# A change to a kernel

A Trainium2 kernel in Tile for eight cores. Each change is traced through the code before it is run; then its result is given, and at the end why.

## The reference

~~~python
import numpy as np
import jax
import jax.numpy as jnp
def _softmax(x, axis=-1):
    return jax.nn.softmax(x, axis=axis)
def _gelu(x):
    return jax.nn.gelu(x, approximate=True)
def _silu(x):
    return jax.nn.silu(x)
def _sigmoid(x):
    return jax.nn.sigmoid(x)
def _layernorm(x, axis=-1, eps=1e-05):
    m = jnp.mean(x, axis=axis, keepdims=True)
    v = jnp.var(x, axis=axis, keepdims=True)
    return (x - m) / jnp.sqrt(v + eps)
def _scatter_add(tgt, idx, src, axis=0):
    return tgt.at[idx].add(src)
def _segment_sum(src, seg, n):
    return jax.ops.segment_sum(src, seg, n)
kernel_name = 'mk_adj_resnorm_d1_adj_r2_546442'
def setup_float32(seed: int=0):
    np.random.seed(seed)
    _w = jnp.asarray
    def _rec_inputs():
        import jax
        import jax.numpy as jnp
        _gk = jax.random.key(0)
        x = 7.22e-05 + 1 * jax.random.normal(jax.random.fold_in(_gk, 1), (16, 512, 256), jnp.float32)
        _w = (1.0 + jnp.arange(512, dtype=jnp.float32)) ** (-0.5)
        _w = _w / _w.mean()
        _pij = jnp.clip(0.0078125 * _w[:, None] * _w[None, :], 0.0, 1.0)
        _a = jax.random.uniform(jax.random.fold_in(_gk, 2), (512, 512)) < _pij
        _a = jnp.logical_or(_a, jnp.swapaxes(_a, -1, -2))
        _a = jnp.logical_or(_a, jnp.eye(512, dtype=bool))
        _af = _a.astype(jnp.float32)
        _af = _af * jax.random.uniform(jax.random.fold_in(_gk, 3), (512, 512), jnp.float32, 0.05, 0.00390622)
        adj = _af
        return (x, adj)
    x, adj = _rec_inputs()
    def _L0_gnn_setup():
        import jax, jax.numpy as jnp
        import numpy as np
        B, N, D, T = (64, 128, 256, 3)
        def _lin(v, W, b):
            return jnp.einsum('...i,oi->...o', v, W) + b
        key = jax.random.key(0)
        ks = jax.random.split(key, 12)
        s2 = 1.0 / np.sqrt(2 * D)
        s1 = 1.0 / np.sqrt(D)
        return {'x': jax.random.normal(ks[0], (B, N, D), jnp.float32), 'in_mat': jax.random.uniform(ks[1], (N, N), jnp.float32) / N, 'out_mat': jax.random.uniform(ks[2], (N, N), jnp.float32) / N, 'w3_w': jax.random.normal(ks[3], (D, 2 * D), jnp.float32) * s2, 'w3_b': jnp.zeros((D,), jnp.float32), 'u3_w': jax.random.normal(ks[4], (D, D), jnp.float32) * s1, 'u3_b': jnp.zeros((D,), jnp.float32), 'w4_w': jax.random.normal(ks[5], (D, 2 * D), jnp.float32) * s2, 'w4_b': jnp.zeros((D,), jnp.float32), 'w5_w': jax.random.normal(ks[6], (D, 2 * D), jnp.float32) * s2, 'w5_b': jnp.zeros((D,), jnp.float32), 'u5_w': jax.random.normal(ks[7], (D, D), jnp.float32) * s1, 'u5_b': jnp.zeros((D,), jnp.float32)}
    _L0_gnn_all = _L0_gnn_setup()
    _L0_gnn_in = {k: v for k, v in _L0_gnn_all.items() if k in ('w3_w', 'w3_b', 'u3_w', 'u3_b', 'w4_w', 'w4_b', 'w5_w', 'w5_b', 'u5_w', 'u5_b')}
    del _L0_gnn_all
    return {'x': x, 'adj': adj, 'L0_gnn_w3_w': _L0_gnn_in['w3_w'], 'L0_gnn_w3_b': _L0_gnn_in['w3_b'], 'L0_gnn_u3_w': _L0_gnn_in['u3_w'], 'L0_gnn_u3_b': _L0_gnn_in['u3_b'], 'L0_gnn_w4_w': _L0_gnn_in['w4_w'], 'L0_gnn_w4_b': _L0_gnn_in['w4_b'], 'L0_gnn_w5_w': _L0_gnn_in['w5_w'], 'L0_gnn_w5_b': _L0_gnn_in['w5_b'], 'L0_gnn_u5_w': _L0_gnn_in['u5_w'], 'L0_gnn_u5_b': _L0_gnn_in['u5_b']}
def reference_float32(x, adj, L0_gnn_w3_w, L0_gnn_w3_b, L0_gnn_u3_w, L0_gnn_u3_b, L0_gnn_w4_w, L0_gnn_w4_b, L0_gnn_w5_w, L0_gnn_w5_b, L0_gnn_u5_w, L0_gnn_u5_b):
    import jax
    import jax.numpy as jnp
    def _L0_gnn_ref(x, in_mat, out_mat, w3_w, w3_b, u3_w, u3_b, w4_w, w4_b, w5_w, w5_b, u5_w, u5_b):
        import jax, jax.numpy as jnp
        import numpy as np
        B, N, D, T = (64, 128, 256, 3)
        def _lin(v, W, b):
            return jnp.einsum('...i,oi->...o', v, W) + b
        h = x
        for _ in range(T):
            a_in = jnp.einsum('nm,bmd->bnd', in_mat, h)
            a_out = jnp.einsum('nm,bmd->bnd', out_mat, h)
            av = jnp.concatenate([a_in, a_out], axis=-1)
            z = jax.nn.sigmoid(_lin(av, w3_w, w3_b) + _lin(h, u3_w, u3_b))
            r = jax.nn.sigmoid(_lin(av, w4_w, w4_b) + _lin(h, u3_w, u3_b))
            hv = jnp.tanh(_lin(av, w5_w, w5_b) + _lin(r * h, u5_w, u5_b))
            h = (1.0 - z) * h + z * hv
        return h
    x = _layernorm(x + _L0_gnn_ref(x, adj, adj, L0_gnn_w3_w, L0_gnn_w3_b, L0_gnn_u3_w, L0_gnn_u3_b, L0_gnn_w4_w, L0_gnn_w4_b, L0_gnn_w5_w, L0_gnn_w5_b, L0_gnn_u5_w, L0_gnn_u5_b), axis=-1)
    return x
_drawn_inputs = setup_float32
def setup_float32(seed=0):
    import zlib
    import numpy as np
    out = dict(_drawn_inputs(seed))
    spreads = {'L0_gnn_w3_b': (0.0, 0.46),
     'L0_gnn_u3_b': (0.0, 0.406),
     'L0_gnn_w4_b': (0.0, 0.8),
     'L0_gnn_w5_b': (0.0, 0.1),
     'L0_gnn_u5_b': (0.0, 0.1)}
    factors = {'L0_gnn_w3_w': 2.889, 'L0_gnn_w4_w': 7.03}
    for name, (base, spread) in spreads.items():
        noise = np.random.default_rng([zlib.crc32(name.encode()), seed]).standard_normal(out[name].shape)
        drawn = base * np.exp(spread * noise) if base else spread * noise
        out[name] = jnp.asarray(drawn.astype(out[name].dtype))
    for name, factor in factors.items():
        out[name] = (out[name] * factor).astype(out[name].dtype)
    return out
def setup_inputs():
    return {k: jnp.asarray(v).astype(jnp.bfloat16) for k, v in setup_float32(0).items()}
def reference(**inputs):
    out = reference_float32(**{k: v.astype(jnp.float32) for k, v in inputs.items()})
    return jax.tree.map(lambda v: v.astype(jnp.bfloat16), out)
~~~

## The kernel

This version passes the check below.

~~~python
from concourse import bass, mybir
from concourse.masks import make_identity
from concourse.replica_groups import get_cc_xor_peer_info
BF = mybir.dt.bfloat16
F32 = mybir.dt.float32
I32 = mybir.dt.int32
ACT = mybir.ActivationFunctionType
ALU = mybir.AluOpType
EPS = 1e-5
T = 3
GROUPS = [list(range(8))]
PIECES = [(b, t) for b in range(2) for t in range(4)]
NEAR_FAR = (2, 4, 5, 6, 7)
ARRIVALS = [(ci, lo, hi) for ci in range(8) for lo, hi in ([(1, 3), (4, 7)] if ci in NEAR_FAR else [(1, 7)])]
def input_shard_spec():
    return {"x": (("core_a", "core_b", "hbm"), None, None)}
def kernel(tc, ins, outs):
    nc = tc.nc
    out = outs[0]
    x, adj = ins["x"], ins["adj"]
    with (
        tc.sbuf_pool(name="c", bufs=1) as c,
        tc.sbuf_pool(name="w", bufs=2) as w,
        tc.sbuf_pool(name="s", bufs=4) as s,
        tc.psum_pool(name="pa", bufs=2) as pa,
        tc.psum_pool(name="pr", bufs=2) as pr,
        tc.psum_pool(name="pv", bufs=2) as pv,
        tc.psum_pool(name="pt", bufs=2) as pt,
        tc.manual_schedule(engines={mybir.EngineType.PE, mybir.EngineType.DVE, mybir.EngineType.Activation, mybir.EngineType.Pool}),
    ):
        xt = [c.tile([128, 4, 256], BF, name=f"x{b}") for b in range(2)]
        xv = [x[b].rearrange("(t p) d -> p t d", t=4) for b in range(2)]
        adj_sb = c.tile([128, 4, 512], BF, name="adj_sb")
        adjv = adj.rearrange("(t p) m -> p t m", t=4)
        adjT = c.tile([128, 4, 512], BF, name="adjT")
        xT = [c.tile([128, 2, 512], BF, name=f"xT{b}") for b in range(2)]
        rawT = {n: c.tile([128, 4, 256], BF, name=f"raw_{n}") for n in ("w4", "w5")}
        raw_w3 = c.tile([128, 2, 512], BF, name="raw_w3")
        WT = {n: c.tile([128, 2, 256], BF, name=f"{n}T") for n in ("u3", "w4", "w5", "d", "u5")}
        def wT(dst, n):
            nc.sync.dma_start_transpose(out=dst[:], in_=ins[f"L0_gnn_{n}_w"][:, :])
        nc.sync.dma_start(out=adj_sb[:, 0:1, :], in_=adjv[:, 0:1, :])
        nc.scalar.dma_start(out=adj_sb[:, 1:2, :], in_=adjv[:, 1:2, :])
        nc.sync.dma_start(out=adj_sb[:, 2:3, :], in_=adjv[:, 2:3, :])
        nc.scalar.dma_start(out=adj_sb[:, 3:4, :], in_=adjv[:, 3:4, :])
        dummy = c.tile([128, 512], BF, name="dummy")
        nc.vector.memset(dummy[:], 0.0)
        warm = s.tile([128, 1], F32, name="warm")
        nc.scalar.activation(warm[:], dummy[:, 0:1], ACT.Sigmoid)
        nc.sync.dma_start(out=xt[0][:], in_=xv[0])
        nc.sync.dma_start_transpose(out=xT[0][:], in_=x[0, :, :])
        wT(WT["u3"], "u3")
        wT(rawT["w4"], "w4")
        wT(rawT["w5"], "w5")
        wT(WT["u5"], "u5")
        nc.sync.dma_start(out=xt[1][:], in_=xv[1])
        nc.sync.dma_start_transpose(out=xT[1][:], in_=x[1, :, :])
        ident = c.tile([128, 128], BF, name="ident")
        make_identity(nc, ident[:])
        brows = c.tile([128, 128], BF, name="brows")
        nc.gpsimd.memset(brows[:], 0.0)
        for i, n in enumerate(("w3", "u3", "w4", "w5", "u5")):
            nc.gpsimd.dma_start(out=brows[2 * i:2 * i + 2, :], in_=ins[f"L0_gnn_{n}_b"].rearrange("(o p) -> o p", p=128))
        nc.gpsimd.dma_start(out=raw_w3[:], in_=ins["L0_gnn_w3_w"].rearrange("(o p) k -> p o k", p=128))
        nident = c.tile([128, 128], BF, name="nident")
        nc.gpsimd.tensor_scalar(nident[:], ident[:], -1.0, None, ALU.mult)
        zero = c.tile([128, 1], F32, name="zero")
        nc.gpsimd.memset(zero[:], 0.0)
        mhalf = c.tile([128, 2], F32, name="mhalf")
        nc.gpsimd.memset(mhalf[:], -0.5)
        bias = c.tile([128, 3, 2], F32, name="bias")
        bcol = c.tile([128, 5, 2], F32, name="bcol")
        def bias_cols():
            ps = pt.tile([128, 128], BF, name="ps_t")
            nc.tensor.transpose(ps[:], brows[:], ident[:])
            nc.vector.tensor_copy(bcol[:], ps[:, 0:10].rearrange("p (i o) -> p i o", o=2))
            for i, (a, b) in enumerate(((0, 1), (2, 1), (3, 4))):
                nc.gpsimd.tensor_add(bias[:, i, :], bcol[:, a, :], bcol[:, b, :])
        brow = c.tile([128, 256], BF, name="brow")
        nc.gpsimd.memset(brow[:], 0.0)
        for i, n in enumerate(("w5", "u5")):
            nc.sync.dma_start(out=brow[i:i + 1, :], in_=ins[f"L0_gnn_{n}_b"].rearrange("(a d) -> a d", a=1))
        ones = c.tile([128, 128], BF, name="ones")
        nc.gpsimd.memset(ones[:], 1.0)
        recv = [c.tile([128, 8, 256], BF, name=f"recv{i}") for i in range(len(PIECES))]
        ybf = [t[:, 0, :] for t in recv]
        stats9 = [c.tile([128, 9], F32, name=f"stats{i}") for i in range(len(PIECES))]
        for n in (512, 512, 512, 512, 256):
            ps = pv.tile([128, n], F32, name="ps_v")
            nc.tensor.matmul(ps[:], dummy[:, 0:128], dummy[:, 0:n], start=True, stop=True)
        def evac(o, i, eng):
            if eng == "v":
                nc.vector.tensor_copy(o, i)
            else:
                nc.scalar.copy(o, i)
        for t in range(4):
            ps = (pt if t % 2 else pa).tile([128, 4, 128], BF, name="ps_t" if t % 2 else "ps_a")
            for k in range(4):
                nc.tensor.transpose(ps[:, k, :], adj_sb[:, t, k * 128:(k + 1) * 128], ident[:])
            evac(adjT[:, :, t * 128:(t + 1) * 128], ps[:], "vavv"[t])
        s_w3 = c.tile([128, 2, 256], BF, name="s_w3")
        hT = [xT[0], xT[1]]
        htok = [xt[0], xt[1]]
        def mm(ps, W, src, o, start=False, stop=False):
            for k in range(2):
                nc.tensor.matmul(ps[:], W[:, k, o * 128:(o + 1) * 128], src[k], start=start and k == 0, stop=stop and k == 1, skip_group_check=True)
        class Step:
            def __init__(self, b, cols):
                self.b, self.cols = b, cols
                self.n = n = cols.stop - cols.start
                self.h = [hT[b][:, k, cols] for k in range(2)]
                self.aT = w.tile([128, 2, n], BF, name=f"aT_{n}")
                self.r = w.tile([128, 2, n], BF, name=f"r_{n}")
                self.z = w.tile([128, 2, n], BF, name=f"z_{n}")
                self.v = w.tile([128, 2, n], BF, name=f"v_{n}")
                self.rh = w.tile([128, 2, n], BF, name=f"rh_{n}")
                self.new = w.tile([128, 2, n], BF, name=f"new{b}_{n}")
            def agg(self, d, width=512):
                ps = pa.tile([128, self.n], F32, name="ps_a")
                for j in range(0, 512, width):
                    for k in range(4):
                        nc.tensor.matmul(ps[:, j:j + width], htok[self.b][:, k, d * 128:(d + 1) * 128], adjT[:, k, j:j + width], start=j == k == 0, stop=k == 3, skip_group_check=True)
                evac(self.aT[:, d, :], ps[:], "a")
            def hu(self):
                self.a = [self.aT[:, k, :] for k in range(2)]
                self.R = [pr.tile([128, self.n], F32, name="ps_r") for _ in range(2)]
                for o in range(2):
                    mm(self.R[o], WT["u3"], self.h, o, start=True)
            def w4(self):
                for o in range(2):
                    mm(self.R[o], WT["w4"], self.a, o, stop=True)
                    nc.scalar.activation(self.r[:, o, :], self.R[o][:], ACT.Sigmoid, bias=bias[:, 1, o:o + 1])
            def reset(self):
                for o in range(2):
                    nc.vector.tensor_mul(self.rh[:, o, :], self.r[:, o, :], self.h[o])
            def gate_r(self):
                self.w4()
                self.reset()
            def gate_v(self):
                self.V = [pv.tile([128, self.n], F32, name="ps_v") for _ in range(2)]
                for o in range(2):
                    mm(self.V[o], WT["w5"], self.a, o, start=True)
            def gate_z(self):
                for o in range(2):
                    mm(self.R[o], WT["d"], self.a, o, stop=True)
                    nc.scalar.activation(self.z[:, o, :], self.R[o][:], ACT.Sigmoid, bias=bias[:, 0, o:o + 1])
                nc.vector.tensor_mul(self.r[:], self.z[:], hT[self.b][:, :, self.cols])
                nc.vector.tensor_sub(self.r[:], hT[self.b][:, :, self.cols], self.r[:])
            def cand(self):
                for o in range(2):
                    mm(self.V[o], WT["u5"], [self.rh[:, k, :] for k in range(2)], o, stop=True)
                    nc.scalar.activation(self.v[:, o, :], self.V[o][:], ACT.Tanh, bias=bias[:, 2, o:o + 1])
            def zv(self, o):
                nc.vector.tensor_mul(self.v[:, o, :], self.v[:, o, :], self.z[:, o, :])
            def state(self, o):
                nc.vector.tensor_add(self.new[:, o, :], self.v[:, o, :], self.r[:, o, :])
            def out_v(self):
                self.cand()
                for o in range(2):
                    self.zv(o)
                    self.state(o)
            def to_tok(self):
                ht = w.tile([128, 4, 256], BF, name=f"htok{self.b}")
                for o in range(2):
                    nc.sync.dma_start_transpose(out=ht[:, :, o * 128:(o + 1) * 128], in_=self.new[:, o, :])
                return ht
        class Norm:
            def tok(self, t, src, I=None, start=False, stop=False):
                for o in range(2):
                    nc.tensor.matmul(self.Y[t][:, o * 128:(o + 1) * 128], src[:, o, t * 128:(t + 1) * 128], (I or ident)[:], start=start and o == 0, stop=stop, skip_group_check=True)
            def stats(self, t):
                self.st[t] = stats9[self.ci + t]
                nc.vector.bn_stats(self.st[t][:, 0:6], self.Y[t])
            def aggr(self, t):
                nc.vector.bn_aggr(self.mv[:, t, :], self.st[t][:])
            def rstd(self, t):
                nc.gpsimd.tensor_tensor(self.rs[:, t:t + 1], self.mv[:, t, 1:2], mhalf[:, 0:1], ALU.pow)
            def sd(self, t):
                nc.scalar.activation(self.rs[:, t:t + 1], self.mv[:, t, 1:2], ACT.Sqrt, bias=zero[:])
            def inv(self, t):
                nc.vector.reciprocal(self.rs[:, t:t + 1], self.rs[:, t:t + 1])
            def neg(self, t):
                self.nm = s.tile([128, 1], F32, name="nm")
                nc.vector.scalar_tensor_tensor(self.nm[:], self.mv[:, t, 0:1], -1.0, self.rs[:, t:t + 1], ALU.mult, ALU.mult)
            def apply(self, t, engine):
                mv, rs, y, ps = self.mv[:, t, 0:1], self.rs[:, t:t + 1], ybf[self.ci + t], self.Y[t]
                if engine == "a":
                    nc.scalar.activation(y, ps, ACT.Identity, bias=self.nm[:], scale=rs)
                else:
                    nc.vector.tensor_scalar(y, ps, mv, rs, ALU.subtract, ALU.mult)
            def center(self, t):
                nc.vector.tensor_scalar(ybf[self.ci + t], self.Y[t], self.mv[:, t, 0:1], None, ALU.subtract)
            def scale(self, t):
                nc.vector.tensor_scalar(ybf[self.ci + t], ybf[self.ci + t], self.rs[:, t:t + 1], None, ALU.mult)
        class Last(Norm):
            def __init__(self, b, t0, nt, hx):
                self.b, self.nt, self.n = b, nt, nt * 128
                self.cols = slice(t0 * 128, (t0 + nt) * 128)
                self.ci = b * 4 + t0
                self.h = [hT[b][:, k, self.cols] for k in range(2)]
                self.hf = hT[b][:, :, self.cols]
                self.hx = hx
                for n in ("l_a", "l_r", "l_z", "l_v", "l_rh", "l_p"):
                    setattr(self, n[2:], w.tile([128, 2, self.n], BF, name=f"{n}{self.n}"))
                self.V, self.st, self.Y = [None] * 2, [None] * 2, [None] * 2
                self.mv = s.tile([128, 2, 2], F32, name="mv")
                self.rs = s.tile([128, 2], F32, name="rs")
            def agg(self, engines):
                if self.nt == 2:
                    P = [pa.tile([128, 256], F32, name="ps_a")[:] for _ in range(2)]
                else:
                    A = pa.tile([128, 2, 128], F32, name="ps_a")
                    P = [A[:, d, :] for d in range(2)]
                for d in range(2):
                    for k in range(4):
                        nc.tensor.matmul(P[d], htok[self.b][:, k, d * 128:(d + 1) * 128], adjT[:, k, self.cols], start=k == 0 and (self.nt == 2 or d == 0), stop=k == 3, skip_group_check=True)
                    if self.nt == 2:
                        evac(self.a[:, d, :], P[d], engines[d])
                if self.nt == 1:
                    evac(self.a[:], A[:], engines)
            def front(self):
                if self.nt == 2:
                    self.R = [pr.tile([128, 256], F32, name="ps_r")[:] for _ in range(2)]
                else:
                    R = pr.tile([128, 2, 128], F32, name="ps_r")
                    self.R = [R[:, o, :] for o in range(2)]
                for o in range(2):
                    for k in range(2):
                        nc.tensor.matmul(self.R[o], WT["u3"][:, k, o * 128:(o + 1) * 128], self.h[k], start=k == 0 and (self.nt == 2 or o == 0), stop=False, skip_group_check=True)
            def gate(self, os, W, dst, bi):
                for o in os:
                    for k in range(2):
                        nc.tensor.matmul(self.R[o], WT[W][:, k, o * 128:(o + 1) * 128], self.a[:, k, :], start=False, stop=k == 1, skip_group_check=True)
                for o in os:
                    nc.scalar.activation(dst[:, o, :], self.R[o], ACT.Sigmoid, bias=bias[:, bi, o:o + 1])
            def gate_r(self):
                for os in ([0], [1]) if self.nt == 2 else ([0, 1],):
                    self.gate(os, "w4", self.r, 1)
            def gate_z(self, *os):
                self.gate(os, "d", self.z, 0)
            def rhm(self, sl=slice(0, 2)):
                nc.vector.tensor_mul(self.rh[:, sl, :], self.r[:, sl, :], self.hf[:, sl, :])
            def gate_v(self, o):
                if o == 0:
                    self.V = pv.tile([128, 2, 256], F32, name="ps_v")
                mm(self.V[:, o, :], WT["w5"], [self.a[:, k, :] for k in range(2)], o, start=o == 0)
            def out_k(self, k):
                for o in range(2):
                    nc.tensor.matmul(self.V[:, o, :], WT["u5"][:, k, o * 128:(o + 1) * 128], self.rh[:, k, :], start=False, stop=k == 1, skip_group_check=True)
            def tanh(self):
                for o in range(2):
                    nc.scalar.activation(self.v[:, o, :], self.V[:, o, :], ACT.Tanh, bias=bias[:, 2, o:o + 1])
            def zv(self):
                nc.vector.tensor_sub(self.p[:], self.v[:], self.hf)
                nc.vector.tensor_mul(self.v[:], self.p[:], self.z[:])
            def residual(self):
                nc.vector.tensor_add(self.v[:], self.v[:], self.hx)
            def gate_vt(self, i):
                sl = slice(i * 128, i * 128 + 128)
                V = pv.tile([128, 2, 128], F32, name="ps_v")
                for o in range(2):
                    mm(V[:, o, :], WT["w5"], [self.a[:, k, sl] for k in range(2)], o, start=o == 0)
                    nc.tensor.matmul(V[:, o, :], brow[:, o * 128:(o + 1) * 128], ones[:], start=False, stop=False, skip_group_check=True)
                self.V[i] = V
            def out_vt(self, i):
                sl = slice(i * 128, i * 128 + 128)
                for o in range(2):
                    mm(self.V[i][:, o, :], WT["u5"], [self.rh[:, k, sl] for k in range(2)], o, stop=True)
                nc.scalar.activation(self.v[:, :, sl], self.V[i][:], ACT.Tanh)
            def zh(self):
                nc.vector.tensor_mul(self.p[:], self.z[:], self.hf)
            def hx_zh(self):
                nc.vector.tensor_sub(self.hx, self.hx, self.p[:])
            def zvt(self, i):
                sl = slice(i * 128, i * 128 + 128)
                nc.vector.tensor_mul(self.v[:, :, sl], self.v[:, :, sl], self.z[:, :, sl])
            def tok_s(self, t):
                self.Y[t] = pt.tile([128, 256], F32, name="ps_t")[:]
                self.tok(t, self.v, start=True, stop=True)
            def tok_x(self, t):
                pool, name = (pt, "ps_t") if self.nt == 2 else (pa, "ps_a")
                self.Y[t] = pool.tile([128, 256], F32, name=name)[:]
                self.tok(t, self.hx, start=True)
        def h_plus_x(b, t0, eng):
            hx = c.tile([128, 2, 256], BF, name=f"hx{b}{t0}")
            cols = slice(t0 * 128, t0 * 128 + 256)
            eng.tensor_add(hx[:], hT[b][:, :, cols], xT[b][:, :, cols])
            return hx
        def halves_sum(n):
            for o in range(2):
                sl = slice(o * 128, (o + 1) * 128)
                nc.vector.tensor_add(WT[n][:, :, sl], rawT[n][:, 0:2, sl], rawT[n][:, 2:4, sl])
        full = slice(0, 512)
        A = Step(0, full)
        A.agg(0, 128)
        bias_cols()
        A.agg(1)
        A.hu()
        nc.vector.tensor_add(s_w3[:], raw_w3[:, :, 0:256], raw_w3[:, :, 256:512])
        ps = pt.tile([128, 2, 256], BF, name="ps_t")
        for k in range(2):
            for o in range(2):
                nc.tensor.transpose(ps[:, k, o * 128:(o + 1) * 128], s_w3[:, o, k * 128:(k + 1) * 128], ident[:])
        halves_sum("w4")
        A.w4()
        halves_sum("w5")
        nc.vector.tensor_sub(WT["d"][:], ps[:], WT["w4"][:])
        A.reset()
        A.gate_v()
        A.gate_z()
        A.out_v()
        seq = [(1, i, full, None) for i in range(1)]
        for i in range(1, T - 1):
            seq += [(0, i, full, None), (1, i, full, None)]
        def finish(st):
            htok[st.b] = st.to_tok()
            hT[st.b] = st.new
        finish(A)
        for t in stats9:
            nc.gpsimd.memset(t[:, 6:8], 0.0)
            nc.gpsimd.memset(t[:, 8:9], 256 * EPS)
        for b, i, cols, _ in seq:
            S = Step(b, cols)
            S.agg(0)
            S.agg(1)
            S.hu()
            S.gate_r()
            S.gate_v()
            S.gate_z()
            if (b, i) != (1, T - 2):
                S.out_v()
                finish(S)
                if (b, i) == (0, T - 2):
                    hx00, hx02 = (h_plus_x(0, t0, nc.gpsimd) for t0 in (0, 2))
        S.cand()
        C0 = Last(0, 0, 2, hx00[:])
        C0.agg("aa")
        C0.front()
        C0.gate_r()
        S.zv(0)
        S.state(0)
        S.zv(1)
        C0.rhm(slice(0, 1))
        S.state(1)
        C0.rhm(slice(1, 2))
        finish(S)
        hx10 = h_plus_x(1, 0, nc.gpsimd)
        with tc.collective(replica_groups=GROUPS, shared_outs=[t[:, 1:8] for t in recv], sems=len(ARRIVALS)) as cc:
            ov = out.rearrange("(r b) (t p) d -> b t p r d", b=2, t=4)
            def send(*cis):
                for arm in tc.SwitchCoreId([mybir.EngineType.Pool]):
                    rank = arm.logical % 8
                    if rank:
                        peer = get_cc_xor_peer_info(arm.logical, rank, node_id_4=arm.node_id_4)
                        for ci in cis:
                            g = next(i for i, (cj, lo, hi) in enumerate(ARRIVALS) if cj == ci and lo <= rank <= hi)
                            cc.remote_dma(recv[ci][:, rank], ybf[ci], remote_sem=cc.sems[g], pid=peer.peer_pid, routing_id=peer.peer_routing_id, dma_engine_mask=peer.peer_dma_mask)
                    elif 0 in cis:
                        cc.wait_entry_barrier(synchronizes=[t[:, 1:8] for t in recv])
            def store(*cis):
                for arm in tc.SwitchCoreId([mybir.EngineType.Pool, mybir.EngineType.SP]):
                    if arm.logical % 8:
                        continue
                    inc = [bin(get_cc_xor_peer_info(arm.logical + r, r, node_id_4=arm.node_id_4).peer_dma_mask).count("1") if r else 0 for r in range(8)]
                    for i, (ci, lo, hi) in enumerate(ARRIVALS):
                        if ci not in cis:
                            continue
                        b, t = PIECES[ci]
                        cc.wait_inc(cc.sems[i], sum(inc[lo:hi + 1]), acquire=[recv[ci][:, lo:hi + 1]])
                        lo = lo if lo > 1 else 0
                        nc.sync.dma_start(out=ov[b, t, :, lo:hi + 1, :], in_=recv[ci][:, lo:hi + 1])
            C1, C2 = Last(0, 2, 2, hx02[:]), Last(1, 0, 2, hx10[:])
            def new_v(L, P=None):
                L.gate_v(0)
                L.gate_v(1)
                if P:
                    P.tok_s(0)
                    P.tok_s(1)
                L.gate_z(0)
                L.out_k(0)
                L.gate_z(1)
                L.out_k(1)
                L.tanh()
            hx12 = h_plus_x(1, 2, nc.vector)
            new_v(C0)
            C1.agg("va")
            C1.front()
            C0.zv()
            C0.residual()
            C1.gate_r()
            C1.rhm(slice(0, 1))
            C1.rhm(slice(1, 2))
            new_v(C1, C0)
            C0.stats(0)
            C0.aggr(0)
            C0.rstd(0)
            C0.stats(1)
            C0.aggr(1)
            C0.rstd(1)
            C0.apply(0, "v")
            C2.agg("va")
            C0.neg(1)
            C0.apply(1, "a")
            send(0)
            send(1)
            store(0, 1)
            C2.front()
            C1.zv()
            C1.tok_x(0)
            C2.gate_r()
            C1.tok(0, C1.v, stop=True)
            C1.tok_x(1)
            C1.tok(1, C1.v, stop=True)
            C2.gate_vt(0)
            C1.stats(0)
            C1.aggr(0)
            C1.rstd(0)
            C2.rhm()
            C1.stats(1)
            C1.neg(0)
            C1.aggr(1)
            C1.rstd(1)
            C2.gate_z(0)
            C2.gate_z(1)
            C2.gate_vt(1)
            C1.apply(0, "a")
            send(2)
            C2.zh()
            C2.hx_zh()
            C1.neg(1)
            C2.out_vt(0)
            C2.out_vt(1)
            D, E = (Last(1, 2 + i, 1, hx12[:, :, i * 128:(i + 1) * 128]) for i in range(2))
            D.agg("a")
            C1.apply(1, "a")
            E.agg("a")
            C2.zvt(0)
            C2.zvt(1)
            store(2, 3)
            send(3)
            C2.tok_x(0)
            C2.tok(0, C2.v, stop=True)
            for L in (D, E):
                L.front()
                L.gate_r()
            C2.tok_x(1)
            C2.tok(1, C2.v, stop=True)
            C2.stats(0)
            C2.aggr(0)
            C2.rstd(0)
            C2.center(0)
            D.rhm()
            C2.stats(1)
            C2.scale(0)
            send(4)
            C2.aggr(1)
            E.rhm()
            C2.rstd(1)
            D.gate_z(0, 1)
            D.gate_vt(0)
            D.out_vt(0)
            E.gate_z(0, 1)
            E.gate_vt(0)
            D.zh()
            D.zvt(0)
            C2.neg(1)
            C2.apply(1, "a")
            E.zh()
            store(4, 5)
            send(5)
            D.tok_x(0)
            D.tok(0, D.p, nident)
            D.tok(0, D.v, stop=True)
            E.out_vt(0)
            D.stats(0)
            D.aggr(0)
            D.rstd(0)
            E.tok_x(0)
            E.tok(0, E.p, nident)
            E.zvt(0)
            E.tok(0, E.v, stop=True)
            D.center(0)
            D.scale(0)
            E.stats(0)
            E.aggr(0)
            E.sd(0)
            E.center(0)
            E.inv(0)
            E.scale(0)
            store(6, 7)
            send(6, 7)
~~~

## The check

Each version is built for the chip and then run in the instruction-level simulator with its race detector on. The run must end, and the outputs must be finite and agree with the reference within bounds. A version can fail by a data race, a semaphore race, a deadlock, NaN or inf, wrong values, a read of memory that it has not written, or a refusal by the build. The simulator fills memory that was never written with NaN and refuses most reads of bytes that still belong to an earlier tile. Tile gives a tile its slot at its first write; tiles of one tag take their slots in the order in which the code first writes them, while other ready work may be reordered; a deadlock over slots is found when the kernel is built.

## Change 1, to the kernel above

~~~diff
--- before.py
+++ after.py
@@ -64,8 +64,6 @@
         nc.gpsimd.dma_start(out=raw_w3[:], in_=ins["L0_gnn_w3_w"].rearrange("(o p) k -> p o k", p=128))
         nident = c.tile([128, 128], BF, name="nident")
         nc.gpsimd.tensor_scalar(nident[:], ident[:], -1.0, None, ALU.mult)
-        zero = c.tile([128, 1], F32, name="zero")
-        nc.gpsimd.memset(zero[:], 0.0)
         mhalf = c.tile([128, 2], F32, name="mhalf")
         nc.gpsimd.memset(mhalf[:], -0.5)
         bias = c.tile([128, 3, 2], F32, name="bias")
@@ -175,10 +173,6 @@
                 nc.vector.bn_aggr(self.mv[:, t, :], self.st[t][:])
             def rstd(self, t):
                 nc.gpsimd.tensor_tensor(self.rs[:, t:t + 1], self.mv[:, t, 1:2], mhalf[:, 0:1], ALU.pow)
-            def sd(self, t):
-                nc.scalar.activation(self.rs[:, t:t + 1], self.mv[:, t, 1:2], ACT.Sqrt, bias=zero[:])
-            def inv(self, t):
-                nc.vector.reciprocal(self.rs[:, t:t + 1], self.rs[:, t:t + 1])
             def neg(self, t):
                 self.nm = s.tile([128, 1], F32, name="nm")
                 nc.vector.scalar_tensor_tensor(self.nm[:], self.mv[:, t, 0:1], -1.0, self.rs[:, t:t + 1], ALU.mult, ALU.mult)
@@ -192,6 +186,10 @@
                 nc.vector.tensor_scalar(ybf[self.ci + t], self.Y[t], self.mv[:, t, 0:1], None, ALU.subtract)
             def scale(self, t):
                 nc.vector.tensor_scalar(ybf[self.ci + t], ybf[self.ci + t], self.rs[:, t:t + 1], None, ALU.mult)
+            def center_neg(self, t):
+                nc.scalar.activation(ybf[self.ci + t], self.Y[t], ACT.Identity, bias=self.mv[:, t, 0:1], scale=-1.0)
+            def scale_neg(self, t):
+                nc.vector.tensor_scalar(ybf[self.ci + t], ybf[self.ci + t], self.rs[:, t:t + 1], -1.0, ALU.mult, ALU.mult)
         class Last(Norm):
             def __init__(self, b, t0, nt, hx):
                 self.b, self.nt, self.n = b, nt, nt * 128
@@ -452,10 +450,10 @@
             D.rhm()
             C2.stats(1)
             C2.scale(0)
-            send(4)
             C2.aggr(1)
             E.rhm()
             C2.rstd(1)
+            send(4)
             D.gate_z(0, 1)
             D.gate_vt(0)
             D.out_vt(0)
@@ -479,13 +477,13 @@
             E.tok(0, E.p, nident)
             E.zvt(0)
             E.tok(0, E.v, stop=True)
-            D.center(0)
-            D.scale(0)
+            D.center_neg(0)
+            D.scale_neg(0)
+            send(6)
             E.stats(0)
             E.aggr(0)
-            E.sd(0)
+            E.rstd(0)
             E.center(0)
-            E.inv(0)
             E.scale(0)
             store(6, 7)
-            send(6, 7)
+            send(7)
~~~

### Trace

1. The diff, hunk by hunk.
 - Setup: `zero` (4 bytes per partition, pool `c`) and its Pool memset go.
 - `Norm`: `sd` (ScalarE Sqrt) and `inv` (VectorE reciprocal) go.
 - `Norm`: `center_neg` (ScalarE, PSUM `Y[t]` to `ybf`) and `scale_neg` (VectorE, `ybf` in place) are added.
 - `send(4)` moves on Pool from before `C2.aggr(1)` to after `C2.rstd(1)`.
 - Tail: D uses `center_neg`/`scale_neg`, then `send(6)`. E uses `rstd` instead of `sd`/`inv`. `send(6, 7)` becomes `send(6)` before `store(6, 7)` and `send(7)` after it. No tile, tag or semaphore count is added.

2. Removed names. Does anything still read `zero`, `sd` or `inv`? The only reader of `zero` was `bias=zero[:]` inside `sd`. The only calls were `E.sd(0)` and `E.inv(0)`, and both are deleted. `mhalf`, which `rstd` reads, stays and is memset to -0.5. No name is left dangling.

3. Arithmetic of D. ScalarE computes func(scale*in + bias), as the Trainium skill's page "ScalarE: Activation LUTs" states. `center_neg` with `scale=-1.0` and `bias=self.mv[:, t, 0:1]` therefore gives mean - Y. `scale_neg` multiplies by `rs`, then by -1.0: (mean - Y)*rs*(-1) = (Y - mean)*rs. The sign is restored, and rounding to bf16 between the two is symmetric in sign, so precision matches the earlier `center`/`scale`.

4. Does `rs` for E still contain epsilon? `stats9[7]` has columns 0:6 from `bn_stats`, 6:8 zero and column 8 equal to 256*EPS. A third group of count 0, mean 0 and that sum of squares makes the aggregate (M2 + 256*EPS)/256 = var + EPS. `rstd` raises `mv[:, 0, 1:2]` to -0.5, which equals what Sqrt followed by reciprocal gave. The form is the one used for C0, C1, C2 and D.

5. Operand legality. `center_neg` reads `D.Y[0]`, a [128, 256] fp32 PSUM tile within one bank, and writes bf16 to SBUF, not PSUM. Its bias is a [128,1] fp32 SBUF operand and its scale an immediate. `apply(.., "a")` already uses Identity with a pointer bias. `scale_neg` has one fp32 pointer scalar and one fp32 immediate; an immediate is fp32 whatever the other scalar's dtype, and the only tensor input is SBUF. `E.rstd` on Pool has `mv`, `mhalf` and `rs` as operands, all in SBUF, so no PSUM access arises there.

6. PSUM banks. Since nt is 1 for D, `tok_x` takes `D.Y` from `pa`. The late `ps_a` sequence is D.agg, E.agg, D.Y, E.Y over two slots. D.Y takes the slot of D.agg, whose `evac` is on ScalarE well earlier; E.Y takes E.agg's. No later `ps_a` tile needs the slot of D.Y, so the later release by `center_neg` blocks nobody. Could ScalarE reading D.Y collide with VectorE's `bn_stats` on it? `center_neg` needs `mv`, which `D.aggr(0)` writes after `D.stats(0)`, so the two are ordered by data. PE meanwhile writes E.Y, a different tile in a different bank.

7. Is there a cycle over the fixed queue orders in the tail?
 - PE: D.tok_x, D.tok(p), D.tok(v), E.out_vt matmuls, E.tok_x, E.tok(p), E.tok(v).
 - ScalarE: `C2.apply(1)`, E's Tanh, then `center_neg`.
 - VectorE: D.stats, D.aggr, E.zvt, D.scale_neg, E.stats, E.aggr, E.center, E.scale.
 - Pool: D.rstd, send(6), E.rstd, store(6, 7), send(7).
 Tanh needs only the E matmuls and `E.rhm`, all earlier. `E.zvt` needs Tanh. `center_neg` needs `D.aggr`, which precedes `E.zvt` on VectorE. `D.scale_neg` needs `center_neg` and `D.rstd`. `send(6)` needs `D.scale_neg`; `E.rstd` needs `E.aggr`, which VectorE reaches without waiting for `send(6)`. `E.scale` needs `E.rstd` and precedes `send(7)`. Every arrow points forward.

8. Moved `send(4)`. Pool order around it is now `C2.rstd(0)`, `C2.rstd(1)`, `send(4)`. `C2.rstd(1)` waits for `C2.aggr(1)`, which follows `C2.stats(1)` and `C2.scale(0)` on VectorE. `scale(0)` needs `rstd(0)`, already ahead on Pool. `rs[:, 1:2]` and `rs[:, 0:1]` are separate columns. Nothing between the old and new places writes `ybf[4]`. The send only leaves later.

9. Do cores wait on each other in a loop? An arm of rank L sends to the XOR peer L^L = 0, so ranks 1 to 7 send to core 0. In `store`, `if arm.logical % 8: continue` leaves only core 0 waiting. On cores 1 to 7 the tail on Pool is send(6), E.rstd, send(7), with no `wait_inc` between. On core 0 both send calls are empty, since the entry barrier belongs to `0 in cis`. Core 0's store may block, yet its senders need nothing from it beyond the early barrier; `E.rstd` even stands before that store.

10. Semaphore counts. `ARRIVALS` has 2 groups for each of five pieces and 1 for each of three: 13. For piece 6, ranks 1–3 and 4–7 raise two separate semaphores; piece 7 has another two. Splitting the call keeps one increment set per rank per piece, and the `sum(inc[lo:hi + 1])` targets hold. A rank's send of 7 cannot satisfy the wait for 6.

11. Does `send(6)` read finished data, and does anything overwrite it in flight? The source `ybf[6]` is `recv[6][:, 0]`, last written by `D.scale_neg` before the send in code order, which Tile turns into a wait. E writes only `recv[7][:, 0]`. Remote writes land at `recv[6][:, 1:8]` on core 0. The source stays untouched, and core 0's store of slot 0 likewise follows `scale_neg` by data.

12. Weighing. The riskiest new access is ScalarE's `center_neg` read of D.Y and `mv`, followed by VectorE's in-place rescale. It is closed by `self.rs[:, t:t + 1], -1.0, ALU.mult, ALU.mult` for the sign, and by the `mv` dependency on `D.aggr(0)` for the order. The split sends keep their semaphores and form no cycle. The forecast is that this version passes.

Verdict before the run: it passes the check (chance of passing: 93 in 100).

### Result

The version passed the check.

## Why change 1 passed

A near version gave wrong values:

~~~text
AssertionError: relative error 2.744954e-02 > 2e-2
assert 0.02744953755377984 < 0.02
~~~

From that version to this one:

~~~diff
--- before.py
+++ after.py
@@ -485,5 +485,5 @@
             E.rstd(0)
             E.center(0)
+            E.scale(0)
             store(6, 7)
-            E.scale(0)
             send(7)
~~~

The weak point is E's last write to piece 7 against core 0's store of it. `ybf` is `t[:, 0, :]` of `recv`, so `E.center(0)` and `E.scale(0)` write `recv[7][:, 0]`. In `store`, piece 7's first arrival group is `(1, 3)`, and `lo = lo if lo > 1 else 0` widens the DMA to `recv[7][:, 0:4]`. The DMA thus also carries core 0's own result.

Tile keeps the code's order between a write and a read of the same bytes. With `E.scale(0)` before `store(6, 7)`, the DMA waits for the scaled data. The `cc.wait_inc` acquire covers only `recv[ci][:, lo:hi + 1]` before widening, slots 1 to 3, so it does not order slot 0.

The near version differs only in putting `E.scale(0)` after `store(6, 7)`. The read then comes first in the code and takes centered, unscaled values; the scale follows as a later write. Nothing is unordered, so the message is a value error, 2.744954e-02 against 2e-2. Likely only core 0's piece 7 is wrong, 1 of 64 pieces, because the other cores' `send(7)` still follows their scale; the message names no piece. The rule comes from the code and Tile's dependency tracking.

The trace in hindsight. The forecast was right. Steps 3, 7 and 11 carry most of it: sign restored, no cycle, sources finished. Step 11 closes store-after-scale only for piece 6; for piece 7, step 7 says `E.scale` "precedes `send(7)`" and never tests it against `store(6, 7)`, the place where the near version breaks.

Step 9's "Core 0's store may block" is true only of the store's DMA on SP, which reads the acquired slots and waits for their count. It is false if read as a stop on Pool, as the remark that `E.rstd` "even stands before that store" reads it: `cc.wait_inc` by default executes nothing and holds no engine; later accesses of the acquired buffers wait. The 13 groups of step 10 recount correctly (5 × 2 + 3 × 1).

Step 4's reading of the `bn_aggr` columns is inferred from the memset values. The pass settles the sign of `scale_neg` and the use of `rstd` for E within the bounds; the chip was not run.

To carry over. When sends, stores and in-place rescales are reordered around a collective, check for each buffer that its last local write comes before every reader in the code, including a store widened to take in the core's own slot, and not only before the send.
